# A change to a kernel

A Trainium2 kernel in Tile for eight cores. Each change is traced through the code before it is run; then its result is given, and at the end why.

## The inputs

From the reference program:

~~~python
kernel_name = 'mk_adj_resnorm_d4_adj_r2_e7fe7d'
~~~

The reference program's inputs, by name, type and shape, before any split over the cores:

~~~text
x: bfloat16 [2048, 256]
adj: bfloat16 [2048, 2048]
L0_gnn_W_sa: bfloat16 [256, 256]
L0_gnn_a_sa: bfloat16 [1, 512]
L0_gnn_W_gcnb: bfloat16 [256, 256]
L0_gnn_b_gcnb: bfloat16 [256]
L0_gnn_Wa: bfloat16 [1, 512]
L0_gnn_ba: bfloat16 [1]
L0_gnn_Wb: bfloat16 [1, 512]
L0_gnn_bb: bfloat16 [1]
L1_gnn_W: bfloat16 [8, 256, 32]
L1_gnn_b: bfloat16 [8, 32]
L2_gnn_W: bfloat16 [256, 256]
L2_gnn_b: bfloat16 [256]
L3_gnn_W: bfloat16 [256, 256]
L3_gnn_b: bfloat16 [256]
~~~

## The kernel

This version passes the check below.

~~~python
from concourse import bass, mybir
from concourse.masks import make_identity
BF = mybir.dt.bfloat16
F32 = mybir.dt.float32
ALU = mybir.AluOpType
ACT = mybir.ActivationFunctionType
ENG = mybir.EngineType
C8 = ("core_a", "core_b", "hbm")
EPS = 1e-5
CC = 0.01 / 0.99
def input_shard_spec():
    return {"x": (C8, None), "adj": (C8, None)}
def kernel(tc, ins, outs):
    nc = tc.nc
    ins = {k: v[:] for k, v in ins.items()}
    out = outs[0]
    groups = [list(range(8))]
    with tc.sbuf_pool(name="sb", bufs=1) as sb, tc.psum_pool(name="ps", bufs=1) as ps:
        def S(shape, dt, name, **kw):
            return sb.tile(shape, dt, name=name, **kw)
        xg0 = [S([128, 8, 256], BF, f"xg0_{t}") for t in range(2)]
        srg = S([128, 8, 4], F32, "srg")
        xg = [[S([128, 8, 256], BF, f"xg_{l}_{t}") for t in range(2)] for l in range(4)]
        sg = [[S([128, 8, 1], F32, f"sg_{l}_{t}") for t in range(2)] for l in range(3)]
        shared = [a[:] for p in sg for a in p] + [a[:] for a in xg0] + [srg[:]] + [a[:] for p in xg for a in p]
        ones = S([128, 128], BF, "ones")
        nc.vector.memset(ones[:], 1.0)
        nc.scalar.preload_act_table_set("exp_and_others")
        epst = S([128, 1], F32, "epst")
        nc.vector.memset(epst[:], EPS)
        dge = S([128, 1], F32, "dge")
        nc.vector.memset(dge[:], 1e-8)
        mhalf = S([128, 1], F32, "mhalf")
        nc.vector.memset(mhalf[:], -0.5)
        x_own = S([128, 2, 256], BF, "x_own")
        nc.sync.dma_start(out=x_own[:], in_=ins["x"].rearrange("(t p) d -> p t d", p=128))
        wsa = S([128, 2, 256], BF, "wsa")
        nc.sync.dma_start(out=wsa[:], in_=ins["L0_gnn_W_sa"].rearrange("(h p) e -> p h e", p=128))
        a_row = S([1, 512], BF, "a_row")
        nc.scalar.dma_start(out=a_row[:], in_=ins["L0_gnn_a_sa"])
        wrow = S([8, 128], BF, "wrow")
        adjn = [S([128, 2, 512], BF, f"adjn{g}") for g in range(4)]
        adj_v = ins["adj"].rearrange("(t p) m -> p t m", p=128)
        def adj_ld(eng, g):
            eng.dma_start(out=adjn[g][:], in_=adj_v[:, :, g * 512 : (g + 1) * 512])
        adj_ld(nc.sync, 0)
        adj_ld(nc.sync, 1)
        adj_ld(nc.sync, 2)
        bab = S([128, 2], BF, "bab")
        babf = S([128, 2], F32, "babf")
        wg = S([128, 2, 258], BF, "wg")
        bg = S([1, 256], BF, "bg")
        w1 = S([128, 2, 256], BF, "w1")
        w2n = S([128, 2, 256], BF, "w2n")
        w3n = S([128, 2, 256], BF, "w3n")
        b1 = S([128, 256], BF, "b1")
        b2 = S([128, 256], BF, "b2")
        b3 = S([128, 256], BF, "b3")
        ident = S([128, 128], BF, "ident")
        make_identity(nc, ident[:])
        EN = {ENG.PE, ENG.DVE, ENG.Activation, ENG.Pool, ENG.SP}
        with tc.collective(replica_groups=groups, shared_outs=shared, sems=17) as cc, tc.manual_schedule(engines=EN):
            sems = list(cc.sems)
            def bcast(i, dst, src, pat):
                inc = cc.remote_dma_broadcast_einops(dst, src, remote_sem=sems[i], repeat=pat)
                cc.wait_inc(sems[i], inc, acquire=[dst])
            dmy = ps.tile([128, 512], F32, name="dmy", tag="dmy", bufs=1)
            def warm(n):
                for _ in range(n):
                    nc.tensor.matmul(dmy[:], lhsT=ones[:, 0:128], rhs=ones[:, 0:1].to_broadcast([128, 512]), start=True, stop=True, skip_group_check=True)
            def PT(shape, dt, name, tag, bufs):
                return ps.tile(shape, dt, name=name, tag=tag, bufs=bufs)
            aT = S([128, 16, 256], BF, "aT")
            tps = []
            def adj_t(g):
                tp = PT([128, 4, 256], BF, "tp", "tp", 2)
                tps.append(tp)
                for j in range(4):
                    for t in range(2):
                        nc.tensor.transpose(tp[:, j, t * 128 : (t + 1) * 128], adjn[g][:, t, j * 128 : (j + 1) * 128], ident[:])
            def adj_c(eng, g):
                (nc.scalar.copy if eng else nc.vector.tensor_copy)(aT[:, g * 4 : g * 4 + 4, :], tps[g][:])
            warm(5)
            a_ps = PT([128, 512], F32, "a_ps", "y", 2)
            nc.tensor.matmul(a_ps[:], lhsT=ones[0:1, 0:128], rhs=a_row[:], start=True, stop=True)
            xT_ps = PT([128, 2, 256], BF, "xT_ps", "acc", 2)
            for t in range(2):
                for h in range(2):
                    nc.tensor.transpose(xT_ps[:, h, t * 128 : (t + 1) * 128], x_own[:, t, h * 128 : (h + 1) * 128], ident[:])
            xT = S([128, 2, 256], BF, "xT")
            nc.scalar.copy(xT[:], xT_ps[:])
            bcast(1, xg0[0][:], x_own[:, 0, :], "R p d -> S p R d")
            vf = S([128, 2, 2], F32, "vf")
            junk = S([128, 256], F32, "junk")
            vc = S([128, 2, 1], BF, "vc")
            vl = S([128, 2, 128], BF, "vl")
            def vec(s):
                for h in range(2):
                    nc.vector.scalar_tensor_tensor(
                        out=junk[:], in0=wsa[:, h, :], scalar=1.0, in1=a_ps[:, (1 - s) * 256 : (2 - s) * 256],
                        op0=ALU.mult, op1=ALU.mult, accum_out=vf[:, h, s : s + 1],
                    )
            vec(0)
            nc.vector.tensor_copy(vc[:], vf[:, :, 0:1])
            warm(1)
            adj_t(0)
            sr_ps = PT([128, 2], F32, "sr_ps", "y", 2)
            k = 0
            for t in range(2):
                for h in range(2):
                    nc.tensor.matmul(sr_ps[:, t : t + 1], lhsT=xT[:, h, t * 128 : (t + 1) * 128], rhs=vc[:, h, :], start=(k == 0), stop=(k == 3), skip_group_check=True)
                    k += 1
            sr = S([128, 2, 2], F32, "sr")
            nc.scalar.activation(sr[:, 1, :], sr_ps[:], ACT.Exp, scale=-0.01)
            nc.scalar.activation(sr[:, 0, :], sr_ps[:], ACT.Copy, scale=-1.0)
            adj_ld(nc.scalar, 3)
            bcast(0, srg[:], sr[:].rearrange("p a t -> p (a t)"), "R p f -> S p R f")
            bcast(2, xg0[1][:], x_own[:, 1, :], "R p d -> S p R d")
            nc.gpsimd.memset(wrow[0:1, 0:1], 0.0)
            nc.sync.dma_start(out=wrow[0:4, :], in_=ins["L0_gnn_Wa"].rearrange("o (k p) -> (o k) p", p=128))
            nc.sync.dma_start(out=wrow[4:8, :], in_=ins["L0_gnn_Wb"].rearrange("o (k p) -> (o k) p", p=128))
            nc.sync.dma_start(out=wg[:, :, 0:256], in_=ins["L0_gnn_W_gcnb"].rearrange("(h p) e -> p h e", p=128))
            nc.sync.dma_start(out=bg[:], in_=ins["L0_gnn_b_gcnb"].unsqueeze(0))
            nc.sync.dma_start(out=bab[:, 0:1], in_=ins["L0_gnn_ba"].partition_broadcast(128))
            nc.sync.dma_start(out=bab[:, 1:2], in_=ins["L0_gnn_bb"].partition_broadcast(128))
            for h in range(2):
                nc.sync.dma_start(out=w1[:, h].rearrange("p (h e) -> p h e", h=8), in_=ins["L1_gnn_W"].rearrange("h (k p) e -> k p h e", p=128)[h])
            nc.sync.dma_start(out=b1[:], in_=ins["L1_gnn_b"].rearrange("h e -> (h e)").partition_broadcast(128))
            nc.sync.dma_start(out=w2n[:], in_=ins["L2_gnn_W"].rearrange("(h p) e -> p h e", p=128))
            nc.sync.dma_start(out=w3n[:], in_=ins["L3_gnn_W"].rearrange("(h p) e -> p h e", p=128))
            nc.sync.dma_start(out=b2[:], in_=ins["L2_gnn_b"].partition_broadcast(128))
            nc.sync.dma_start(out=b3[:], in_=ins["L3_gnn_b"].partition_broadcast(128))
            vec(1)
            adj_c(0, 0)
            for h in range(2):
                nc.vector.tensor_scalar(vl[:, h, :], ones[:, 0:128], vf[:, h, 1:2], None, op0=ALU.mult)
            adj_t(1)
            adj_c(1, 1)
            sl_ps = PT([128, 256], F32, "sl_ps", "sl", 1)
            for h in range(2):
                nc.tensor.matmul(sl_ps[:], lhsT=vl[:, h, :], rhs=xT[:, h, :], start=(h == 0), stop=(h == 1))
            accA = [PT([128, 264], F32, f"accA{t}", "acc", 2) for t in range(2)]
            lhs0 = lambda kk: xg0[kk // 8][:, kk % 8, :]
            def mm(acc, lhs, rhsT, t, ks, first, last):
                for i, (kk, c) in enumerate(ks):
                    for h in range(2):
                        nc.tensor.matmul(
                            acc[:, h * 128 : (h + 1) * 128], lhsT=lhs(kk)[:, h * 128 : (h + 1) * 128], rhs=rhsT[:, c, t * 128 : (t + 1) * 128],
                            start=(first and i == 0 and h == 0), stop=(last and i == len(ks) - 1 and h == 1), skip_group_check=True,
                        )
            KS = [[(t2 * 8 + r, r * 2 + t2) for r in range(8)] for t2 in range(2)]
            for t in range(2):
                mm(accA[t], lhs0, aT, t, KS[0][:2], True, False)
            for t in range(2):
                mm(accA[t], lhs0, aT, t, KS[0][2:4], False, False)
            adj_t(2)
            for t in range(2):
                mm(accA[t], lhs0, aT, t, KS[1][:4], False, False)
            adj_t(3)
            wr_ps = PT([128, 8], BF, "wr_ps", "y", 2)
            nc.tensor.transpose(wr_ps[:], wrow[:], ident[0:8, 0:8])
            vx = S([128, 2, 3], BF, "vx")
            tab = S([128, 2, 2], F32, "tab")
            epn = S([128, 2], F32, "epn")
            eT = S([128, 16, 256], BF, "eT")
            qm = S([128, 16, 256], BF, "qm")
            ex = S([128, 16, 256], BF, "ex")
            def e_exp(g):
                for kk in range(g * 4, g * 4 + 4):
                    nc.scalar.activation(ex[:, kk, :], sl_ps[:], ACT.Exp, scale=-0.99, bias=srg[:, kk // 2, kk % 2 : kk % 2 + 1])
            def e_qm(g):
                for kk in range(g * 4, g * 4 + 4):
                    nc.vector.tensor_scalar(qm[:, kk, :], aT[:, kk, :], 0.0, srg[:, kk // 2, 2 + kk % 2 : 3 + kk % 2], op0=ALU.not_equal, op1=ALU.mult)
            def e_min(g):
                a, b = g * 4, g * 4 + 4
                nc.vector.tensor_tensor(eT[:, a:b, :], ex[:, a:b, :], qm[:, a:b, :], op=ALU.min)
            for g in range(4):
                e_exp(g)
            e_qm(0)
            adj_c(0, 2)
            e_qm(1)
            e_qm(2)
            adj_c(0, 3)
            wrs = S([128, 8], BF, "wrs")
            nc.vector.tensor_copy(wrs[:], wr_ps[:])
            wv = wrs[:].rearrange("p (w k) -> p k w", w=2)
            for h in range(2):
                nc.gpsimd.tensor_copy(vx[:, h, 0:2], wv[:, 2 + h])
                nc.gpsimd.tensor_copy(wg[:, h, 256:258], wv[:, h])
            nc.gpsimd.tensor_copy(vx[:, :, 2:3], vf[:, :, 1:2])
            nc.gpsimd.tensor_copy(babf[:], bab[:])
            e_min(1)
            e_min(0)
            for t in range(2):
                mm(accA[t], lhs0, aT, t, KS[0][4:6] + KS[1][4:6], False, False)
            for t in range(2):
                mm(accA[t], lhs0, aT, t, KS[0][6:] + KS[1][6:], False, True)
            def evac(eng, acc, name):
                s = S([128, 256], BF, name, tag="accs", bufs=4)
                if eng == 0:
                    nc.vector.tensor_copy(s[:], acc[:, 0:256])
                else:
                    nc.scalar.copy(s[:], acc[:, 0:256])
                return s
            KN = [(t2 * 8 + r, r * 2 + t2) for r in range(8) for t2 in range(2)]
            sm_ps = PT([128, 2, 3], F32, "sm_ps", "y", 2)
            k = 0
            for t in range(2):
                for h in range(2):
                    nc.tensor.matmul(sm_ps[:, t, :], lhsT=xT[:, h, t * 128 : (t + 1) * 128], rhs=vx[:, h, :], start=(k == 0), stop=(k == 3), skip_group_check=True)
                    k += 1
            sA = [evac(t, accA[t], f"sA{t}") for t in range(2)]
            e_qm(3)
            e_min(2)
            nc.vector.tensor_tensor(tab[:], sm_ps[:, :, 0:2], babf[:].unsqueeze(1).to_broadcast([128, 2, 2]), op=ALU.add)
            e_min(3)
            nc.scalar.activation(epn[:], sm_ps[:, :, 2], ACT.Exp, scale=0.01)
            nc.gpsimd.tensor_scalar(epn[:], epn[:], EPS, None, op0=ALU.mult)
            tb = S([128, 2, 256], F32, "tb")
            att = S([128, 2, 2], F32, "att")
            cst = S([128, 2, 2], F32, "cst")
            rc0 = S([128, 2], F32, "rc0")
            yb = [None, None]
            def post_a(t):
                yb[t] = PT([128, 258], F32, f"yb{t}", "y", 2)
                for h in range(2):
                    nc.tensor.matmul(yb[t][:], lhsT=sA[t][:, h * 128 : (h + 1) * 128], rhs=wg[:, h, :], start=(h == 0), stop=False, skip_group_check=True)
                nc.tensor.matmul(yb[t][:, 0:256], lhsT=ones[0:1, 0:128], rhs=bg[:], start=False, stop=True, skip_group_check=True)
                nc.vector.tensor_tensor(cst[:, t, :], yb[t][:, 256:258], tab[:, t, :], op=ALU.add)
                w_mean(0, 0, t)
                nc.scalar.activation(att[:, t, :], cst[:, t, :], ACT.Tanh, scale=0.5)
                nc.vector.tensor_scalar(cst[:, t, :], att[:, t, :], 0.5, 0.5, op0=ALU.mult, op1=ALU.add)
                nc.vector.reciprocal(rc0[:, t : t + 1], cst[:, t, 0:1])
                nc.scalar.activation(tb[:, t, :], yb[t][:, 0:256], ACT.Copy, scale=cst[:, t, 1:2])
            wn = [w2n, w3n]
            wnc = [S([128, 2, 256], BF, f"wnc{i}") for i in range(2)]
            wst = S([128, 4, 6], F32, "wst")
            wmv = S([128, 4, 2], F32, "wmv")
            def w_mean(step, i, h):
                j = 2 * i + h
                if step == 0:
                    nc.vector.bn_stats(wst[:, j, :], wn[i][:, h, :])
                elif step == 1:
                    nc.vector.bn_aggr(wmv[:, j, :], wst[:, j, :])
                else:
                    nc.vector.tensor_scalar(wnc[i][:, h, :], wn[i][:, h, :], wmv[:, j, 0:1], None, op0=ALU.subtract)
            accE = [PT([128, 264], F32, f"accE{t}", "acc", 2) for t in range(2)]
            mm(accE[0], lhs0, eT, 0, KN[:8], True, False)
            post_a(0)
            post_a(1)
            w_mean(0, 1, 0)
            w_mean(1, 0, 0)
            mm(accE[0], lhs0, eT, 0, KN[8:], False, True)
            sE = [None, None]
            sE[0] = evac(1, accE[0], "sE0")
            dn_ps = PT([128, 2], F32, "dn_ps", "tp", 2)
            ca = S([128, 2], F32, "ca")
            def den(t):
                for kk, c in KN:
                    nc.tensor.matmul(dn_ps[:, t : t + 1], lhsT=eT[:, c, t * 128 : (t + 1) * 128], rhs=ones[:, 0:1], start=(t == 0 and c == 0), stop=(t == 1 and c == 15), skip_group_check=True)
                nc.vector.tensor_scalar(ca[:, t : t + 1], dn_ps[:, t : t + 1], epn[:, t : t + 1], rc0[:, t : t + 1], op0=ALU.add, op1=ALU.mult)
                nc.vector.reciprocal(ca[:, t : t + 1], ca[:, t : t + 1])
            den(0)
            w_mean(1, 0, 1)
            w_mean(1, 1, 0)
            ya = [None, None]
            z = [S([128, 256], F32, f"z{t}") for t in range(2)]
            th = [S([128, 256], F32, f"th{t}") for t in range(2)]
            u0 = [S([128, 256], BF, f"u0_{t}") for t in range(2)]
            def send(l, t, u):
                bcast(3 + 2 * l + t, xg[l][t][:], u[:], "R p d -> S p R d")
            def send_s(l, t, sc):
                bcast(11 + 2 * l + t, sg[l][t][:], sc[:], "R p f -> S p R f")
            onesd = S([128, 128], BF, "onesd")
            nc.gpsimd.memset(onesd[:], -1.0 / 256)
            w1c = S([128, 2, 256], BF, "w1c")
            wT = [S([128, 2, 256], BF, f"wT{i}") for i in range(2)]
            def w_t():
                wp = PT([128, 2, 2, 256], BF, "wp", "sl", 1)
                for i in range(2):
                    for oh in range(2):
                        for ih in range(2):
                            nc.tensor.transpose(wp[:, i, ih, oh * 128 : (oh + 1) * 128], wnc[i][:, oh, ih * 128 : (ih + 1) * 128], ident[:])
                return wp
            dst_wc = []
            def center(src, dst, tag, bufs):
                wc = PT([128, 2, 256], F32, "wc", tag, bufs)
                dst_wc.append((dst, wc))
                for h in range(2):
                    nc.tensor.matmul(wc[:, h, :], lhsT=ident[:], rhs=src(h), start=(h == 0), stop=False, skip_group_check=True)
                    for h2 in range(2):
                        nc.tensor.matmul(wc[:, h, :], lhsT=onesd[:], rhs=src(h2), start=False, stop=(h == 1 and h2 == 1), skip_group_check=True)
            lnd = S([128, 2], F32, "lnd")
            lpd = S([128, 2], F32, "lpd")
            sqd = S([128, 2], F32, "sqd")
            epd = S([128, 2], F32, "epd")
            deg = S([128, 2], F32, "deg")
            def post_e(t):
                ya[t] = PT([128, 256], F32, f"ya{t}", "y", 2)
                for h in range(2):
                    nc.tensor.matmul(ya[t][:], lhsT=sE[t][:, h * 128 : (h + 1) * 128], rhs=wsa[:, h, :], start=(h == 0), stop=(h == 1))
                nc.vector.scalar_tensor_tensor(out=z[t][:], in0=ya[t][:], scalar=ca[:, t : t + 1], in1=tb[:, t, :], op0=ALU.mult, op1=ALU.add)
                nc.scalar.activation(th[t][:], z[t][:], ACT.Tanh, scale=0.5)
            def ln0(t):
                nc.vector.scalar_tensor_tensor(out=u0[t][:], in0=th[t][:], scalar=0.5, in1=x_own[:, t, :], op0=ALU.mult, op1=ALU.add)
                send(0, t, u0[t])
            mv = [[S([128, 2], F32, f"mv{l}_{t}") for t in range(2)] for l in range(4)]
            rs = [[S([128, 1], F32, f"rs{l}_{t}") for t in range(2)] for l in range(4)]
            aS = [S([128, 8, 256], BF, f"aS{t}") for t in range(2)]
            def sc1(l, t, r):
                if r % 4 == 3:
                    nc.scalar.activation(aS[t][:, r, :], aT[:, 2 * r + t, :], ACT.Copy, scale=sg[l - 1][t][:, r, :])
                else:
                    nc.vector.tensor_scalar(aS[t][:, r, :], aT[:, 2 * r + t, :], sg[l - 1][t][:, r, :], None, op0=ALU.mult)
            def scale_a(l, t, ra, rb):
                for r in range(ra, rb):
                    sc1(l, t, r)
            def stats(l, t, src):
                st = S([128, 6], F32, f"st{l}_{t}")
                nc.vector.bn_stats(st[:], src)
                if l == 0 and t == 1:
                    sc1(1, 0, 0)
                nc.vector.bn_aggr(mv[l][t][:], st[:])
            def rstd0(t):
                vv = S([128, 1], F32, f"vv{t}")
                if t == 1:
                    sc1(1, 0, 1)
                nc.vector.tensor_scalar(vv[:], mv[0][t][:, 1:2], EPS, None, op0=ALU.add)
                nc.gpsimd.tensor_tensor(rs[0][t][:], vv[:], mhalf[:], op=ALU.pow)
                send_s(0, t, rs[0][t])
            post_e(0)
            w_mean(0, 1, 1)
            w_mean(2, 0, 0)
            mm(accE[1], lhs0, eT, 1, KN[:8], True, False)
            ln0(0)
            w_mean(1, 1, 1)
            mm(accE[1], lhs0, eT, 1, KN[8:], False, True)
            sE[1] = evac(1, accE[1], "sE1")
            stats(0, 0, u0[0][:])
            rstd0(0)
            w_mean(2, 0, 1)
            den(1)
            post_e(1)
            w_mean(2, 1, 0)
            w_mean(2, 1, 1)
            ln0(1)
            nc.scalar.preload_act_table_set("natural_log_exp_and_others")
            stats(0, 1, u0[1][:])
            rstd0(1)
            center(lambda h: w1[:, h, :], w1c, "tp", 2)
            wp = w_t()
            dg_ps = PT([128, 2], F32, "dg_ps", "tp", 2)
            for t in range(2):
                for kk in range(16):
                    nc.tensor.matmul(
                        dg_ps[:, t : t + 1], lhsT=aT[:, kk, t * 128 : (t + 1) * 128], rhs=ones[:, 0:1],
                        start=(t == 0 and kk == 0), stop=(t == 1 and kk == 15), skip_group_check=True,
                    )
            bb = [[b1, b1], [S([128, 256], F32, f"bb2_{t}") for t in range(2)], [S([128, 256], F32, f"bb3_{t}") for t in range(2)]]
            def resid(l, t, u, sc):
                tmp = S([128, 256], F32, f"tmp{l}_{t}")
                rr = S([128, 256], BF, f"r{l}_{t}")
                nc.vector.tensor_scalar(tmp[:], u, mv[l - 1][t][:, 0:1], sc[:], op0=ALU.subtract, op1=ALU.mult)
                nc.gpsimd.tensor_tensor(rr[:], tmp[:], bb[l - 1][t][:], op=ALU.add)
                return rr
            uu, rsl = u0, rs[0]
            for l in range(1, 4):
                cur = xg[l - 1]
                yprev = y if l > 1 else None
                acc = [PT([128, 264], F32, f"acc{l}_{t}", "acc", 2) for t in range(2)]
                y = [PT([128, 256], F32, f"yy{l}_{t}", "y", 2) for t in range(2)] if l < 3 else [a[:, 0:256] for a in acc]
                def mml(n, t, rs_, first, last):
                    for i, r in enumerate(rs_):
                        if l == 3:
                            nc.tensor.matmul(
                                y[n], lhsT=aS[t][:, r, n * 128 : (n + 1) * 128], rhs=cur[t][:, r, :],
                                start=(first and i == 0), stop=(last and i == len(rs_) - 1), skip_group_check=True,
                            )
                            continue
                        for h in range(2):
                            nc.tensor.matmul(
                                acc[n][:, h * 128 : (h + 1) * 128], lhsT=cur[t][:, r, h * 128 : (h + 1) * 128], rhs=aS[t][:, r, n * 128 : (n + 1) * 128],
                                start=(first and i == 0 and h == 0), stop=(last and i == len(rs_) - 1 and h == 1), skip_group_check=True,
                            )
                RO = [0, 1, 2, 4, 5, 6, 3, 7]
                rr = [None, None]
                scale_a(l, 0, 2 if l == 1 else 0, 8)
                src = [v[:] for v in uu] if l < 3 else [v[:] for v in yprev]
                rr[0] = resid(l, 0, src[0], rsl[0])
                if l == 1:
                    nc.scalar.copy(w1c[:], dst_wc[0][1][:])
                scale_a(l, 1, 0, 8)
                rr[1] = resid(l, 1, src[1], rsl[1])
                if l == 1:
                    nc.vector.tensor_copy(deg[:], dg_ps[:])
                    nc.vector.tensor_scalar(epd[:], deg[:], 1e-8, EPS, op0=ALU.add, op1=ALU.mult)
                    nc.gpsimd.tensor_scalar(bb[1][0][:], b2[:], deg[:, 0:1], None, op0=ALU.mult)
                if l == 2:
                    for t in range(2):
                        nc.gpsimd.tensor_scalar(bb[2][t][:], b3[:], sqd[:, t : t + 1], None, op0=ALU.mult)
                for i, r in enumerate(RO):
                    for n in range(2):
                        mml(n, 0, [r], i == 0, False)
                def ident_r(t):
                    nc.tensor.matmul(y[t][:], lhsT=ident[:], rhs=rr[t][:], start=(l < 3), stop=False, skip_group_check=True)
                def wmm(t, s):
                    if t == 0:
                        ident_r(t)
                    for h in range(2):
                        rhs = w1c[:, h, :] if l == 1 else wT[l - 2][:, h, :]
                        nc.tensor.matmul(y[t][:], lhsT=s[:, h * 128 : (h + 1) * 128], rhs=rhs, start=False, stop=(h == 1), skip_group_check=True)
                def rT_in(t):
                    for h in range(2):
                        nc.tensor.transpose(rT_ps[t][:, h], rr[t][:, h * 128 : (h + 1) * 128], ident[:])
                    nc.vector.tensor_copy(rT[t][:], rT_ps[t])
                def v_r(t):
                    for h in range(2):
                        nc.tensor.matmul(vp[t][:], lhsT=rT[t][:, h, :], rhs=wT[1][:, h, :], start=(h == 0), stop=False, skip_group_check=True)
                def v_s(t, s):
                    for h in range(2):
                        nc.tensor.matmul(vp[t][:], lhsT=s[:, h * 128 : (h + 1) * 128], rhs=w23[:, h, :], start=False, stop=(h == 1), skip_group_check=True)
                if l == 2:
                    rT_all = PT([128, 2, 2, 128], BF, "rT_all", "sl", 1)
                    rT_ps = [rT_all[:, t] for t in range(2)]
                    rT = [S([128, 2, 128], BF, f"rT{t}") for t in range(2)]
                    vp = [PT([128, 256], F32, f"vp{t}", "tp", 2) for t in range(2)]
                    rT_in(0)
                mml(0, 1, RO[:5], False, False)
                if l == 3:
                    ident_r(0)
                mml(0, 1, RO[5:], False, True)
                if l < 3:
                    s0 = evac(1, acc[0], f"s{l}_0")
                mml(1, 1, RO[:4], False, False)
                if l == 2:
                    v_r(0)
                    v_s(0, s0)
                if l < 3:
                    wmm(0, s0)
                if l == 2:
                    rT_in(1)
                mml(1, 1, RO[4:6], False, False)
                if l == 2:
                    v_r(1)
                ident_r(1)
                mml(1, 1, RO[6:], False, True)
                lv = [S([128, 1], F32, f"lv{l}_{t}") for t in range(2)]
                un = [S([128, 256], BF, f"u{l}_{t}") for t in range(2)]
                rq = [S([128, 1], F32, f"rq{t}") for t in range(2)] if l == 2 else rs[l]
                def ev(t):
                    nc.scalar.copy(un[t][:], y[t][:] if l == 1 else vp[t][:])
                    send(l, t, un[t])
                def rstd(t):
                    nc.scalar.activation(lv[t][:], mv[l][t][:, 1:2], ACT.Ln, bias=epst[:] if l < 3 else epd[:, t : t + 1])
                    nc.scalar.activation(rs[l][t][:], lv[t][:], ACT.Exp, scale=-0.5, bias=lnd[:, t : t + 1] if l == 2 else 0.0)
                    if l < 3:
                        send_s(l, t, rs[l][t])
                def rstd_q(t):
                    nc.scalar.activation(rq[t][:], lv[t][:], ACT.Exp, scale=-0.5, bias=lpd[:, t : t + 1])
                def fin(t):
                    nc.vector.tensor_scalar(un[t][:], y[t][:], mv[l][t][:, 0:1], rs[l][t][:], op0=ALU.subtract, op1=ALU.mult)
                    send(l, t, un[t])
                if l < 3:
                    ev(0)
                    if l == 1:
                        nc.gpsimd.tensor_scalar(bb[1][1][:], b2[:], deg[:, 1:2], None, op0=ALU.mult)
                        nc.scalar.activation(lnd[:], deg[:], ACT.Ln, bias=dge[:])
                        nc.scalar.activation(sqd[:], lnd[:], ACT.Exp, scale=0.5)
                        nc.gpsimd.tensor_scalar(lpd[:], lnd[:], 0.5, None, op0=ALU.mult)
                        nc.gpsimd.tensor_scalar(lnd[:], lnd[:], -0.5, None, op0=ALU.mult)
                        nc.scalar.copy(wT[1][:], wp[:, 1])
                    stats(l, 0, un[0][:] if l == 1 else y[0][:])
                    s1 = evac(l - 1, acc[1], f"s{l}_1")
                    if l == 1:
                        nc.vector.tensor_copy(wT[0][:], wp[:, 0])
                    if l == 2:
                        v_s(1, s1)
                    wmm(1, s1)
                    rstd(0)
                    ev(1)
                    stats(l, 1, un[1][:] if l == 1 else y[1][:])
                    rstd(1)
                    if l == 2:
                        rstd_q(0)
                        rstd_q(1)
                    if l == 1:
                        w23 = S([128, 2, 256], BF, "w23")
                        gp = PT([128, 2, 256], F32, "gp", "tp", 2)
                        for ih in range(2):
                            for oh in range(2):
                                nc.tensor.matmul(
                                    gp[:, ih, :], lhsT=wnc[0][:, oh, ih * 128 : (ih + 1) * 128], rhs=wT[1][:, oh, :],
                                    start=(ih == 0 and oh == 0), stop=(ih == 1 and oh == 1), skip_group_check=True,
                                )
                        nc.scalar.copy(w23[:], gp[:])
                    warm(3)
                else:
                    stats(l, 0, y[0][:])
                    rstd(0)
                    fin(0)
                    stats(l, 1, y[1][:])
                    rstd(1)
                    fin(1)
                uu, rsl = un, rq
        ov = out.rearrange("(r t p) d -> t p r d", t=2, p=128)
        for t in range(2):
            nc.sync.dma_start(out=ov[t], in_=xg[3][t][:])
~~~

## The check

Each version is built for the chip and then run in the instruction-level simulator with its race detector on. The run must end, and the outputs must be finite and agree with the reference within bounds. A version can fail by a data race, a semaphore race, a deadlock, NaN or inf, wrong values, a read of memory that it has not written, or a refusal by the build. The simulator fills memory that was never written with NaN and refuses most reads of bytes that still belong to an earlier tile. Tile gives a tile its slot at its first write; tiles of one tag take their slots in the order in which the code first writes them, while other ready work may be reordered; a deadlock over slots is found when the kernel is built.

## Change 1, to the kernel above

~~~diff
--- before.py
+++ after.py
@@ -49,7 +49,7 @@
         bab = S([128, 2], BF, "bab")
         babf = S([128, 2], F32, "babf")
         wg = S([128, 2, 258], BF, "wg")
-        bg = S([1, 256], BF, "bg")
+        bg = S([128, 256], BF, "bg")
         w1 = S([128, 2, 256], BF, "w1")
         w2n = S([128, 2, 256], BF, "w2n")
         w3n = S([128, 2, 256], BF, "w3n")
@@ -65,9 +65,9 @@
                 inc = cc.remote_dma_broadcast_einops(dst, src, remote_sem=sems[i], repeat=pat)
                 cc.wait_inc(sems[i], inc, acquire=[dst])
             dmy = ps.tile([128, 512], F32, name="dmy", tag="dmy", bufs=1)
-            def warm(n):
+            def warm(n, dst=dmy):
                 for _ in range(n):
-                    nc.tensor.matmul(dmy[:], lhsT=ones[:, 0:128], rhs=ones[:, 0:1].to_broadcast([128, 512]), start=True, stop=True, skip_group_check=True)
+                    nc.tensor.matmul(dst[:], lhsT=ones[:, 0:128], rhs=ones[:, 0:1].to_broadcast([128, 512]), start=True, stop=True, skip_group_check=True)
             def PT(shape, dt, name, tag, bufs):
                 return ps.tile(shape, dt, name=name, tag=tag, bufs=bufs)
             aT = S([128, 16, 256], BF, "aT")
@@ -120,7 +120,7 @@
             nc.sync.dma_start(out=wrow[0:4, :], in_=ins["L0_gnn_Wa"].rearrange("o (k p) -> (o k) p", p=128))
             nc.sync.dma_start(out=wrow[4:8, :], in_=ins["L0_gnn_Wb"].rearrange("o (k p) -> (o k) p", p=128))
             nc.sync.dma_start(out=wg[:, :, 0:256], in_=ins["L0_gnn_W_gcnb"].rearrange("(h p) e -> p h e", p=128))
-            nc.sync.dma_start(out=bg[:], in_=ins["L0_gnn_b_gcnb"].unsqueeze(0))
+            nc.sync.dma_start(out=bg[:], in_=ins["L0_gnn_b_gcnb"].partition_broadcast(128))
             nc.sync.dma_start(out=bab[:, 0:1], in_=ins["L0_gnn_ba"].partition_broadcast(128))
             nc.sync.dma_start(out=bab[:, 1:2], in_=ins["L0_gnn_bb"].partition_broadcast(128))
             for h in range(2):
@@ -156,9 +156,19 @@
             adj_t(2)
             for t in range(2):
                 mm(accA[t], lhs0, aT, t, KS[1][:4], False, False)
+            dg_ps = PT([128, 2], F32, "dg_ps", "dmy", 1)
+            def degrees(a, b):
+                for kk in range(a, b):
+                    for t in range(2):
+                        nc.tensor.matmul(
+                            dg_ps[:, t : t + 1], lhsT=aT[:, kk, t * 128 : (t + 1) * 128], rhs=ones[:, 0:1],
+                            start=(t == 0 and kk == 0), stop=(t == 1 and kk == 15), skip_group_check=True,
+                        )
+            degrees(0, 8)
             adj_t(3)
             wr_ps = PT([128, 8], BF, "wr_ps", "y", 2)
             nc.tensor.transpose(wr_ps[:], wrow[:], ident[0:8, 0:8])
+            degrees(8, 12)
             vx = S([128, 2, 3], BF, "vx")
             tab = S([128, 2, 2], F32, "tab")
             epn = S([128, 2], F32, "epn")
@@ -209,12 +219,17 @@
                 for h in range(2):
                     nc.tensor.matmul(sm_ps[:, t, :], lhsT=xT[:, h, t * 128 : (t + 1) * 128], rhs=vx[:, h, :], start=(k == 0), stop=(k == 3), skip_group_check=True)
                     k += 1
+            degrees(12, 16)
             sA = [evac(t, accA[t], f"sA{t}") for t in range(2)]
+            nc.vector.tensor_tensor(tab[:], sm_ps[:, :, 0:2], babf[:].unsqueeze(1).to_broadcast([128, 2, 2]), op=ALU.add)
+            nc.scalar.activation(epn[:], sm_ps[:, :, 2], ACT.Exp, scale=0.01)
             e_qm(3)
             e_min(2)
-            nc.vector.tensor_tensor(tab[:], sm_ps[:, :, 0:2], babf[:].unsqueeze(1).to_broadcast([128, 2, 2]), op=ALU.add)
             e_min(3)
-            nc.scalar.activation(epn[:], sm_ps[:, :, 2], ACT.Exp, scale=0.01)
+            deg = S([128, 2], F32, "deg")
+            epd = S([128, 2], F32, "epd")
+            nc.vector.tensor_copy(deg[:], dg_ps[:])
+            nc.vector.tensor_scalar(epd[:], deg[:], 1e-8, EPS, op0=ALU.add, op1=ALU.mult)
             nc.gpsimd.tensor_scalar(epn[:], epn[:], EPS, None, op0=ALU.mult)
             tb = S([128, 2, 256], F32, "tb")
             att = S([128, 2, 2], F32, "att")
@@ -225,7 +240,7 @@
                 yb[t] = PT([128, 258], F32, f"yb{t}", "y", 2)
                 for h in range(2):
                     nc.tensor.matmul(yb[t][:], lhsT=sA[t][:, h * 128 : (h + 1) * 128], rhs=wg[:, h, :], start=(h == 0), stop=False, skip_group_check=True)
-                nc.tensor.matmul(yb[t][:, 0:256], lhsT=ones[0:1, 0:128], rhs=bg[:], start=False, stop=True, skip_group_check=True)
+                nc.tensor.matmul(yb[t][:, 0:256], lhsT=ident[:], rhs=bg[:], start=False, stop=True, skip_group_check=True)
                 nc.vector.tensor_tensor(cst[:, t, :], yb[t][:, 256:258], tab[:, t, :], op=ALU.add)
                 w_mean(0, 0, t)
                 nc.scalar.activation(att[:, t, :], cst[:, t, :], ACT.Tanh, scale=0.5)
@@ -243,13 +258,16 @@
                 elif step == 1:
                     nc.vector.bn_aggr(wmv[:, j, :], wst[:, j, :])
                 else:
-                    nc.vector.tensor_scalar(wnc[i][:, h, :], wn[i][:, h, :], wmv[:, j, 0:1], None, op0=ALU.subtract)
+                    (nc.vector if i else nc.gpsimd).tensor_scalar(wnc[i][:, h, :], wn[i][:, h, :], wmv[:, j, 0:1], None, op0=ALU.subtract)
             accE = [PT([128, 264], F32, f"accE{t}", "acc", 2) for t in range(2)]
             mm(accE[0], lhs0, eT, 0, KN[:8], True, False)
             post_a(0)
             post_a(1)
+            w_mean(1, 0, 0)
+            w_mean(2, 0, 0)
+            w_mean(1, 0, 1)
+            w_mean(2, 0, 1)
             w_mean(0, 1, 0)
-            w_mean(1, 0, 0)
             mm(accE[0], lhs0, eT, 0, KN[8:], False, True)
             sE = [None, None]
             sE[0] = evac(1, accE[0], "sE0")
@@ -261,8 +279,7 @@
                 nc.vector.tensor_scalar(ca[:, t : t + 1], dn_ps[:, t : t + 1], epn[:, t : t + 1], rc0[:, t : t + 1], op0=ALU.add, op1=ALU.mult)
                 nc.vector.reciprocal(ca[:, t : t + 1], ca[:, t : t + 1])
             den(0)
-            w_mean(1, 0, 1)
-            w_mean(1, 1, 0)
+            mm(accE[1], lhs0, eT, 1, KN[:2], True, False)
             ya = [None, None]
             z = [S([128, 256], F32, f"z{t}") for t in range(2)]
             th = [S([128, 256], F32, f"th{t}") for t in range(2)]
@@ -293,8 +310,6 @@
             lnd = S([128, 2], F32, "lnd")
             lpd = S([128, 2], F32, "lpd")
             sqd = S([128, 2], F32, "sqd")
-            epd = S([128, 2], F32, "epd")
-            deg = S([128, 2], F32, "deg")
             def post_e(t):
                 ya[t] = PT([128, 256], F32, f"ya{t}", "y", 2)
                 for h in range(2):
@@ -318,8 +333,8 @@
             def stats(l, t, src):
                 st = S([128, 6], F32, f"st{l}_{t}")
                 nc.vector.bn_stats(st[:], src)
-                if l == 0 and t == 1:
-                    sc1(1, 0, 0)
+                if l < 3 and t == 1:
+                    sc1(l + 1, 0, 0)
                 nc.vector.bn_aggr(mv[l][t][:], st[:])
             def rstd0(t):
                 vv = S([128, 1], F32, f"vv{t}")
@@ -330,15 +345,13 @@
                 send_s(0, t, rs[0][t])
             post_e(0)
             w_mean(0, 1, 1)
-            w_mean(2, 0, 0)
-            mm(accE[1], lhs0, eT, 1, KN[:8], True, False)
+            w_mean(1, 1, 0)
+            mm(accE[1], lhs0, eT, 1, KN[2:], False, True)
             ln0(0)
             w_mean(1, 1, 1)
-            mm(accE[1], lhs0, eT, 1, KN[8:], False, True)
             sE[1] = evac(1, accE[1], "sE1")
             stats(0, 0, u0[0][:])
             rstd0(0)
-            w_mean(2, 0, 1)
             den(1)
             post_e(1)
             w_mean(2, 1, 0)
@@ -349,13 +362,6 @@
             rstd0(1)
             center(lambda h: w1[:, h, :], w1c, "tp", 2)
             wp = w_t()
-            dg_ps = PT([128, 2], F32, "dg_ps", "tp", 2)
-            for t in range(2):
-                for kk in range(16):
-                    nc.tensor.matmul(
-                        dg_ps[:, t : t + 1], lhsT=aT[:, kk, t * 128 : (t + 1) * 128], rhs=ones[:, 0:1],
-                        start=(t == 0 and kk == 0), stop=(t == 1 and kk == 15), skip_group_check=True,
-                    )
             bb = [[b1, b1], [S([128, 256], F32, f"bb2_{t}") for t in range(2)], [S([128, 256], F32, f"bb3_{t}") for t in range(2)]]
             def resid(l, t, u, sc):
                 tmp = S([128, 256], F32, f"tmp{l}_{t}")
@@ -384,7 +390,7 @@
                             )
                 RO = [0, 1, 2, 4, 5, 6, 3, 7]
                 rr = [None, None]
-                scale_a(l, 0, 2 if l == 1 else 0, 8)
+                scale_a(l, 0, 2 if l == 1 else 1, 8)
                 src = [v[:] for v in uu] if l < 3 else [v[:] for v in yprev]
                 rr[0] = resid(l, 0, src[0], rsl[0])
                 if l == 1:
@@ -392,8 +398,6 @@
                 scale_a(l, 1, 0, 8)
                 rr[1] = resid(l, 1, src[1], rsl[1])
                 if l == 1:
-                    nc.vector.tensor_copy(deg[:], dg_ps[:])
-                    nc.vector.tensor_scalar(epd[:], deg[:], 1e-8, EPS, op0=ALU.add, op1=ALU.mult)
                     nc.gpsimd.tensor_scalar(bb[1][0][:], b2[:], deg[:, 0:1], None, op0=ALU.mult)
                 if l == 2:
                     for t in range(2):
@@ -431,14 +435,18 @@
                 mml(0, 1, RO[5:], False, True)
                 if l < 3:
                     s0 = evac(1, acc[0], f"s{l}_0")
-                mml(1, 1, RO[:4], False, False)
                 if l == 2:
                     v_r(0)
+                mml(1, 1, RO[:3], False, False)
+                if l == 2:
+                    rT_in(1)
                     v_s(0, s0)
+                else:
+                    mml(1, 1, RO[3:4], False, False)
                 if l < 3:
                     wmm(0, s0)
                 if l == 2:
-                    rT_in(1)
+                    mml(1, 1, RO[3:4], False, False)
                 mml(1, 1, RO[4:6], False, False)
                 if l == 2:
                     v_r(1)
@@ -470,13 +478,16 @@
                         nc.gpsimd.tensor_scalar(lnd[:], lnd[:], -0.5, None, op0=ALU.mult)
                         nc.scalar.copy(wT[1][:], wp[:, 1])
                     stats(l, 0, un[0][:] if l == 1 else y[0][:])
-                    s1 = evac(l - 1, acc[1], f"s{l}_1")
+                    if l == 2:
+                        rstd(0)
+                    s1 = evac(0, acc[1], f"s{l}_1")
                     if l == 1:
                         nc.vector.tensor_copy(wT[0][:], wp[:, 0])
                     if l == 2:
                         v_s(1, s1)
                     wmm(1, s1)
-                    rstd(0)
+                    if l == 1:
+                        rstd(0)
                     ev(1)
                     stats(l, 1, un[1][:] if l == 1 else y[1][:])
                     rstd(1)
@@ -493,7 +504,7 @@
                                     start=(ih == 0 and oh == 0), stop=(ih == 1 and oh == 1), skip_group_check=True,
                                 )
                         nc.scalar.copy(w23[:], gp[:])
-                    warm(3)
+                    warm(3 - l, PT([128, 512], F32, "dmy2", "dmy", 1))
                 else:
                     stats(l, 0, y[0][:])
                     rstd(0)
~~~

### Trace

1. The diff, in order.
   - `bg` grows from [1,256] to [128,256], and its DMA uses `partition_broadcast(128)`.
   - `warm` takes a `dst`, by default `dmy`.
   - `dg_ps` moves from tag "tp" to tag "dmy" (bufs 1) and is filled by `degrees(0, 8)`, `degrees(8, 12)` and `degrees(12, 16)`, which read `aT`.
   - The `tab` add and the `epn` Exp move up. `deg` and `epd` move to after `e_min(3)`.
   - The bias matmul in `post_a` uses `ident` as lhsT.
   - `w_mean` step 2 for i=0 goes to gpsimd, and the `w_mean` calls are reordered.
   - `accE[1]` is split into KN[:2] and KN[2:].
   - `stats` runs `sc1(l + 1, 0, 0)` for every l < 3 at t=1, and `scale_a(l, 0, ...)` starts at 1 for l > 1.
   - In layer 2, `v_r(0)`, `rT_in(1)`, `v_s` and part of `mml(1, 1, ...)` change places.
   - `rstd(0)` moves up for l=2, and `s1` is always evacuated on VectorE.
   - The last `warm` writes a new tile `dmy2`, 3 - l times.

2. Bias. `bg` now holds the same bias row on all 128 partitions. `lhsT=ident[:]` gives ident.T @ bg = bg, [128,256] into `yb[t][:, 0:256]`, the same sum as a one-row outer product with ones. `ident` is built before the schedule opens and `bg` is loaded on sync before `post_a`. Both operands are bf16 over 128 partitions. Closed.

3. Tag "dmy". First writes come in the order `dmy` (`warm(5)`), `dg_ps`, `dmy2` at l=1, `dmy2` at l=2. Does anything write `dmy` after `dg_ps` has taken its slot? The calls with the default destination are `warm(5)` and `warm(1)`, both earlier than `degrees(0, 8)`. The later call passes its own tile. `dg_ps` is last read by `nc.vector.tensor_copy(deg[:], dg_ps[:])`, long before layer 1 ends, so its slot is free for `dmy2`. Closed.

4. Flags of `dg_ps`. kk is outer and t inner. The first matmul is kk=0, t=0 with start; it clears the bank's bits. Then kk=0, t=1 runs without start and finds its column's bit clear, so it overwrites, as the Trainium skill's PSUM page describes for a matmul without `first_mm`. All later ones add. The stop is at kk=15, t=1, the last. The flags close.

5. Who writes the `aT` that each `degrees` call reads? The writer is `nc.vector.tensor_copy` or `nc.scalar.copy` in `adj_c(eng, g)`, which writes `aT[:, g * 4 : g * 4 + 4, :]`.
   - `degrees(0, 8)`: kk 0..7 are groups 0 and 1. `adj_c(0, 0)` and `adj_c(1, 1)` stand above, before `sl_ps`. Written.
   - `degrees(12, 16)`: kk 12..15 are group 3. `adj_c(0, 3)` stands after `e_qm(2)`, and this call stands after `sm_ps`. Written.
   - `degrees(8, 12)`: kk 8..11 are group 2. The call stands right after `nc.tensor.transpose(wr_ps[:], wrow[:], ident[0:8, 0:8])` and before `vx = S(...)`. The line `adj_c(0, 2)` comes further down, after the four `e_exp(g)` and `e_qm(0)`.

6. Is there an earlier writer of `aT[:, 8:12, :]`? `adj_t(2)` only writes the PSUM tile `tps[2]`. The other `adj_c` calls cover 0..3, 4..7 and 12..15. `aT` is created once, with no memset. The neighbouring consumers confirm the boundary: before `adj_c(0, 2)`, the `mm(accA[t], ...)` calls use KS[0][:4], with c = 0, 2, 4, 6, and KS[1][:4], with c = 1, 3, 5, 7. All are below 8. The slices with c of 8 and above, KS[0][4:6] and onward, stand after both copies.

7. Could a dependency still hold the matmul back until the copy? Dependencies come from the order in which the code accesses a tile. The read at kk=8 is traced first and the copy `adj_c(0, 2)` second, so the edge is write-after-read: the copy waits for the matmul. No read-after-write edge exists, and the TensorE stream is not made to wait for the copy. So lhsT = `aT[:, 8, 0:128]` through `aT[:, 11, 128:256]`, eight loads, takes bytes that nothing has written in this kernel, on every schedule. `aT` has its own slot, so the simulator's fill there is NaN.

8. What follows from it. `dg_ps` columns 0 and 1 take those products, and later adds do not remove a NaN. `deg` copies them, `epd` is formed from them, and `bb[1][0]` is b2 times `deg`. The unwritten read is the origin; NaN would be its later trace.

9. Remaining slots. "tp" now goes tp0 to tp3, `dn_ps`, `wc`, `gp`, `vp0`, `vp1` over two slots. `vp0` takes `wc`'s slot, freed by the `w1c` copy; `vp1` takes `gp`'s, freed by the `w23` copy. No cycle. `accE[1]` begins with KN[:2] after `sA[1]` has evacuated the old tile in its slot, and start and stop still fall on first and last.

10. `w_mean`. For i=0: step 0 of both h in `post_a`, then (1,0,0), (2,0,0), (1,0,1), (2,0,1). Each step has its input. For i=1: (0,1,0), then (0,1,1), (1,1,0), (1,1,1), (2,1,0), (2,1,1). Complete. The gpsimd form touches SBUF only (`wn`, `wmv`, `wnc`), which keeps the engine off PSUM.

11. `sc1(l + 1, 0, 0)` reads `sg[l][0]`. For l=1, `rstd(0)` with its `send_s` precedes `stats(1, 1, ...)`; for l=2 likewise. VectorE then waits on the peers' t=0 statistics, and those need only `stats(l, 0, ...)`, earlier on the same queue. No circle. Slice r=0 of `aS[0]` is rewritten after the layer's `mml` reads, and `scale_a` from 1 fills the rest.

12. Layer 2 order: `v_r(0)` follows `rT_in(0)`, `rT_in(1)` precedes `v_r(1)`, and `v_s(0, s0)` follows `s0`. Each `vp` starts in `v_r` at h=0. Closed.

13. Weighing. Only step 5 to step 7 leaves a fault, and it is certain: `degrees(8, 12)` reads `aT` groups 8..11 ahead of their only writer, with no wait between. The expected failure is a read of memory never written, with NaN in `dg_ps` as its first visible form.

Verdict before the run: it reads memory that it has not written, or goes out of bounds (chance of passing: 3 in 100).

### Result

The version read memory that it had not written, or went out of bounds.

~~~text
concourse.bass_interp.WorkerFailure: Worker process crashed during simulation: 1 (exit code 1), 2 (exit code 1), 3 (exit code 1), 4 (exit code 1), 5 (exit code 1), 6 (exit code 1), 7 (exit code 1), 8 (exit code 1)
Worker 1 raised RuntimeError: Attempt to read data for sbuf tensor aT_161 (id: 46) accessed memory that's uninitialized
(The other workers' errors are in this exception's `raised`, and on stderr.)
~~~

## Trying a fix

Step 5 found it, with steps 6 and 7: the message's unwritten `aT_161` is the tile `aT`, read at slices 8 to 11 by `degrees(8, 12)` before `adj_c(0, 2)`. The repair must trace that call after the copy; the other two `degrees` calls already follow theirs.

~~~diff
--- before.py
+++ after.py
@@ -169,5 +169,4 @@
             wr_ps = PT([128, 8], BF, "wr_ps", "y", 2)
             nc.tensor.transpose(wr_ps[:], wrow[:], ident[0:8, 0:8])
-            degrees(8, 12)
             vx = S([128, 2, 3], BF, "vx")
             tab = S([128, 2, 2], F32, "tab")
@@ -189,4 +188,5 @@
             e_qm(0)
             adj_c(0, 2)
+            degrees(8, 12)
             e_qm(1)
             e_qm(2)
~~~

The eight loads now depend on the copy of group 2, and kk still runs 0 to 15 with one start and one stop. TensorE may wait there for VectorE, whose `e_qm(0)` needs `srg`; every core's send of it needs only earlier TensorE work, and the transposes of group 2 are also earlier, so no circle forms. The remaining risk is a fault in the reordered layers that the first read hid; slots and dependencies recounted there show none. Chance of passing: 88 in 100.

The patched version passed the check.

The run confirms that `degrees(8, 12)` after `adj_c(0, 2)` removes the refused read and that no second fault shows in the simulator; the patched version was not run on a chip. It cures the fault. TensorE's issue order is unchanged, as no TensorE instruction stood between the two places. The forecast's "needs only earlier TensorE work" is too narrow: sending `srg` also needs VectorE's `vc` and ScalarE's two writes of `sr`.

## Why change 1 failed

The rule that decides the case is that Tile derives dependencies from the traced order of accesses. A read traced before the only write of its bytes gets no read-after-write edge, so nothing makes the matmuls wait for the copy. The rule comes from the code order and the run. Before the change, the degree loop over all 16 kk stood after `w_t()`, behind every `adj_c`.

A chip would be harmed too: the matmuls would sum whatever bytes SBUF held into `deg`, hence `epd` and the scaled biases.

The trace in hindsight. The verdict before the run was right, by the right cause. Step 5 decided it by matching each `degrees` range to its `adj_c`; steps 6 and 7 excluded another writer and a saving edge. Step 7's "eight loads" recounts as 4 kk times 2 t. Step 9's slots also recount: taking the two slots in turn gives `wc` and `vp0` one slot, `gp` and `vp1` the other.

Step 11 says that the peers' t=0 statistics "need only" `stats(l, 0, ...)`. They also need ScalarE's `rstd(0)`, which does not wait for the later `sc1`, so its conclusion of no circle holds. Step 13 is false in one detail: NaN in `dg_ps` was not the first visible form, because the simulator refused the read of `aT` itself; its "groups 8..11" are slices 8 to 11, which are group 2. The pass of the patched version agrees with the closures in steps 2 to 4 and 9 to 12 for the simulator.

To carry over. When a reduction over a tile filled group by group is moved earlier, whole or in ranges, match each range that it reads to the copy that fills it and check that the copy stands above the read; Tile orders a read traced before the only write as write-after-read.
